# A change to a kernel

A Trainium2 kernel in Tile. Each change is traced through the code before it is run; then its result is given, and at the end why.

## The inputs

From the reference program:

~~~python
kernel_name = 'mk_decoder_preln_d1_seqx_r8_5a46d4'
~~~

The reference program's inputs, by name, type and shape:

~~~text
x: float32 [32, 128, 128]
ctx_1024: float32 [32, 128, 128]
L0_attn_W_attn: float32 [384, 128]
L0_attn_b_attn: float32 [384]
L0_attn_W_proj: float32 [128, 128]
L0_attn_b_proj: float32 [128]
L0_xattn_Wk: float32 [128, 128]
L0_xattn_Wv: float32 [128, 128]
L0_xattn_bv: float32 [128]
L0_xattn_Wq: float32 [128, 128]
L0_xattn_bq: float32 [128]
L0_xattn_Wo: float32 [128, 128]
L0_xattn_bo: float32 [128]
L0_ffn_router_w: float32 [8, 128]
L0_ffn_w_gate: float32 [8, 128, 256]
L0_ffn_w_up: float32 [8, 128, 256]
L0_ffn_w_down: float32 [8, 256, 128]
L0_ffn_sw_gate: float32 [128, 256]
L0_ffn_sw_up: float32 [128, 256]
L0_ffn_sw_down: float32 [256, 128]
L0_ffn_gate_w: float32 [1, 128]
~~~

## The kernel

This version passes the check below. Parts that the changes do not touch are left out, as marked.

~~~python
from contextlib import ExitStack
import concourse.bass as bass
import concourse.tile as tile
from concourse import mybir
from concourse.masks import make_identity
from concourse._compat import with_exitstack
FP = mybir.dt.float32
AF = mybir.ActivationFunctionType
ALU = mybir.AluOpType
AX = mybir.AxisListType
P = 128
NB = 4
NH = 16
HD = 8
# ... lines 15 to 20 stand in the diff
S_BUFS = 3
URGE = 1
class Plan:
    LATE = {"pe": 0.3, "dve": 0.15, "act": 0.25, "pool": 0.2, "sp": 2.0}
    def __init__(self):
        self.items = []
        self.writers, self.readers = {}, {}
        self.pools = {}
        self.t = {}
    def own(self, key, tile_):
# ... lines 31 to 37 stand in the diff
            after.update(self.writers.get(key, ()))
        for key in w:
            after.update(self.readers.get(key, ()))
        for key in w:
            if key in r or self.readers.get(key):
                self.writers[key] = []
                self.readers[key] = []
            self.writers.setdefault(key, []).append(n)
# ... lines 46 to 52 stand in the diff
        then = [[] for _ in items]
        for n, i in enumerate(items):
            for a in i[4]:
                then[a].append(n)
        uses = {}
# ... lines 58 to 60 left out
        at = [0.0] * len(items)
# ... lines 62 to 66 left out
        order = 0
        by_rank = sorted(range(len(items)), key=lambda n: items[n][2])
        out, behind = set(), 0
        while ready:
            best = {}
            while by_rank[behind] in out:
# ... lines 73 to 79 stand in the diff
                    if key in self.pools and key not in taken:
                        group, bufs, _ = self.pools[key]
                        ring = rings.get(group, [])
                        if len(ring) >= bufs:
                            old = ring[len(ring) - bufs]
# ... lines 85 to 91 left out
            picks = []
            for engine, c in best.items():
                first = min(c)[0]
                t, rank, n = min(
                    (x for x in c if x[0] <= first + look), key=lambda x: (x[1], x[2])
# ... lines 97 to 103 stand in the diff
                    rings.setdefault(group, []).append(key)
                    taken.add(key)
                    self.t[key] = make()
            fn()
# ... lines 108 to 114 stand in the diff
            ready.remove(n)
            out.add(n)
            for m in then[n]:
                at[m] = max(at[m], done)
                left[m] -= 1
# ... lines 120 to 125 left out
def kernel_body(
# ... lines 127 to 145 left out
    sw_gate: bass.AP,
    sw_up: bass.AP,
    sw_down: bass.AP,
    rope_q: bass.AP,
    rope_k: bass.AP,
# ... lines 151 to 156 stand in the diff
    B = x.shape[0]
    NCH = B // NB
    TC = NB * P
# ... lines 160 to 180 stand in the diff
    wqkv_sb = load([P, 3 * P], wqkvT, "wqkv", nc.scalar)
    b_col = load([P, 3], b_attn.rearrange("(s p) -> p s", p=P), "bcol", nc.scalar)
    rq_sb = load([P, 4, 4, QB], rope_q, "ropeq", nc.scalar)
    rk_sb = load([P, P], rope_k, "ropek", nc.scalar)
    causal_sb = load([P, QB], causal, "causal", nc.scalar)
    perm_sb = load([P, P], perm, "perm", nc.scalar)
# ... lines 187 to 193 stand in the diff
    wo_sb = load([P, P], woT, "wo")
    bvx_col = load([P, 1], bv.rearrange("(p o) -> p o", o=1), "bvxcol")
# ... lines 196 to 223 stand in the diff
        t = keep.tile([P, NB, 4, 4, QB], FP, tag=f"vbd{n}", name=f"vbd{n}")
        nc.gpsimd.memset(t, 0.0)
        vbds.append(t)
    for n in range(3):
        t = keep.tile([P, 2, WID], FP, tag=f"pr{n}", name=f"pr{n}")
        nc.vector.memset(t, 0.0)
        prs.append(t)
    rank_b = rank_sb.unsqueeze(1).to_broadcast([P, NB, NE])
    def rows(t):
        return t.unsqueeze(1).to_broadcast([P, NB, P])
    att = ExitStack()
    wk = att.enter_context(tc.tile_pool(name="wk", bufs=2))
    sm = att.enter_context(tc.tile_pool(name="sm", bufs=4))
    ps_s = att.enter_context(tc.tile_pool(name="ps_s", bufs=S_BUFS, space=PSUM))
    ps_m = att.enter_context(tc.tile_pool(name="ps_m", bufs=8 - 2 * S_BUFS, space=PSUM))
    def folded(col, w, b_row, nm):
        wide = const.tile([P, P], FP, tag=f"wide_{nm}", name=f"wide_{nm}")
        nc.vector.tensor_copy(wide, col.to_broadcast([P, P]))
        pm = ps_m.tile([P, P], FP, tag="pm", name=f"pm_fold_{nm}")
        nc.tensor.matmul(pm, wide, w, start=True, stop=True)
# ... lines 244 to 246 left out
    bp_sb = folded(b_col[:, 2:3], wproj_sb, bproj_sb, "p")
    box_sb = folded(bvx_col, wo_sb, bo_sb, "o")
    bqs_col = const.tile([P, 1], FP, tag="bqs", name="bqs_col")
    nc.vector.tensor_scalar(bqs_col, bq_col, float(P) ** -0.5, None, ALU.mult)
    plan = Plan()
# ... lines 252 to 259 stand in the diff
        plan.own(("pr", n), prs[n])
    def tiles(pool, tag, bufs, shape):
        def of(*at):
            key = (tag, *at)
            name = "_".join(str(k) for k in key)
            plan.tile(
                key, tag, bufs,
                lambda: pool.tile(shape, FP, tag=tag, name=name, bufs=bufs),
            )
            return key
        return of
    k_st = tiles(sm, "st", 4, [P, NB, 6])
# ... lines 272 to 283 stand in the diff
    k_nm = tiles(sm, "nm", 3, [P, 2, 4])
    k_pT = tiles(sm, "pT", 4, [P, 2, WID])
    k_rd = tiles(wk, "rd", 2, [P, NB * NH])
    k_rx = tiles(wk, "rx", 1, [P, NB * NH, HD])
    k_rt = tiles(wk, "rt", 1, [P, TC])
    k_rT = tiles(wk, "rT", 1, [P, TC])
    k_yT = tiles(wk, "yT", 1, [P, TC])
    k_xk = tiles(wk, "xk", 2, [P, TC])
    k_xv = tiles(wk, "xv", 2, [P, NB, P])
    k_xq = tiles(wk, "xq", 1, [P, TC])
    k_xnm = tiles(sm, "xnm", 2, [P, NB])
    k_xpr = tiles(wk, "xpr", 1, [P, NB, P])
    k_xden = tiles(sm, "xden", 2, [P, NB])
    k_xrd = tiles(sm, "xrd", 2, [P, NB])
    k_xp = tiles(wk, "xp", 1, [P, NB, P])
    k_xpT = tiles(wk, "xpT", 1, [P, TC])
# ... lines 300 to 307 stand in the diff
            for i in range(NB):
                nc.vector.bn_aggr(T[mv][:, i, :], T[st][:, i, :])
        def root():
            nc.gpsimd.tensor_scalar(T[rs], T[mv][:, :, 1], EPS, None, ALU.add)
# ... lines 312 to 318 stand in the diff
            "pool", 1.25, rank + 0.3, root, r=[mv], w=[rs],
        )
# ... lines 321 to 354 stand in the diff
        plan.add(
            "pool", 1.27, rank + 3,
            lambda: nc.gpsimd.tensor_tensor(xs[c], xs[c], rows(bp_sb), ALU.add),
            r=[("x", c)], w=[("x", c)],
# ... lines 359 to 366 stand in the diff
                flat(T[qT]), T[pq], AF.Identity, bias=b_col[:, 0:1], scale=1.0
            ),
            r=[pq], w=[qT],
        )
        qes = []
        for b in range(NB):
            qe = k_qe(c, b)
            qes.append(qe)
            def widen(b=b, qe=qe):
                nc.gpsimd.tensor_tensor(
                    T[qe],
                    T[qT][:, b].rearrange("p (i q) -> p i q", i=4).unsqueeze(2)
                    .to_broadcast([P, 4, 4, QB]),
                    rq_sb,
# ... lines 381 to 388 stand in the diff
                T[kT], T[pk].rearrange("p (b t) -> p b t", b=NB), b_col[:, 1:2],
                rows(rk_sb), ALU.add, ALU.mult,
# ... lines 391 to 398 stand in the diff
            r=[pv], w=[v],
        )
        vb = ("vbd", c % 2)
        for kb in range(4):
            for j in range(4):
                def place(kb=kb, j=j):
# ... lines 405 to 410 left out
    def heads(c, b, h, qkv, n, first):
        qes, kT, vb, den, yr = qkv
        s, nm, pr, pT = k_s(n), k_nm(n), ("pr", n % 3), k_pT(n)
        qe = qes[b]
        def scores():
            for i in range(4):
                for gg in range(2):
                    lo = 32 * (2 * h + gg)
                    nc.tensor.matmul(
                        T[s][:, gg, LAY * i : LAY * i + QB * (i + 1)],
                        T[qe][lo : lo + 32, i].rearrange("p j q -> p (j q)"),
# ... lines 422 to 428 stand in the diff
            for i in range(4):
                nc.vector.tensor_reduce(
                    T[nm][:, :, i], T[s][:, :, LAY * i : LAY * i + QB * (i + 1)], AX.X,
                    ALU.max, negate=True,
# ... lines 433 to 451 left out
        pTs = (first, pT)
        def values():
            for kb in range(4):
                for g in range(4):
                    src = T[pTs[g // 2]][:, g % 2, P * kb : P * kb + QB]
                    if kb < 3:
                        src = bass.AP(
# ... lines 459 to 461 left out
                    nc.tensor.matmul(
                        T[y][32 * g : 32 * g + 32, QB * kb : P],
                        T[vb][:, b, kb, g, :],
                        src,
                        start=(kb == 0),
# ... lines 467 to 473 stand in the diff
        )
    def self_out(c, qkv, rank):
        _, _, _, den, yr = qkv
        rd, rx, rt, rT, yT = k_rd(c), k_rx(c), k_rt(c), k_rT(c), k_yT(c)
# ... lines 478 to 482 left out
        plan.add(
# ... lines 484 to 486 left out
            ),
            r=[rd], w=[rx],
        )
        plan.add(
# ... lines 491 to 497 stand in the diff
            lambda: nc.gpsimd.tensor_tensor(T[yT], flat(T[yr]), T[rT], ALU.mult),
            r=[yr, rT], w=[yT],
        )
        residual(yT, wproj_sb, "o", c, rank)
    def residual(lhsT, w, nm, c, rank):
        po = tokens(lhsT, w, nm, c, rank)
        plan.add(
            "dve", 0.68, rank,
            lambda: nc.vector.tensor_tensor(flat(xs[c]), T[po], flat(xs[c]), ALU.add),
# ... lines 507 to 516 stand in the diff
        )
        return xk, xv
    def cross(c, rank, xk, xv):
        xn = layernorm("x", c, rank)
        plan.add(
            "pool", 1.27, rank + 2,
            lambda: nc.gpsimd.tensor_tensor(xs[c], xs[c], rows(box_sb), ALU.add),
            r=[("x", c)], w=[("x", c)],
# ... lines 525 to 532 stand in the diff
                T[xq], T[pq], AF.Identity, bias=bqs_col, scale=float(P) ** -0.5
            ),
            r=[pq], w=[xq],
        )
        s, nm, pr, den, rd = k_pm("xs", c), k_xnm(c), k_xpr(c), k_xden(c), k_xrd(c)
        def scores():
# ... lines 539 to 545 stand in the diff
            "dve", 0.68, rank + 2,
            lambda: nc.vector.tensor_reduce(T[nm], rows4(T[s]), AX.X, ALU.max, negate=True),
            r=[s], w=[nm],
        )
# ... lines 550 to 560 left out
        xp, xpT, xcT = k_xp(c), k_xpT(c), k_xcT(c)
# ... lines 562 to 569 left out
        pc = k_pm("xc", c)
        def mix():
            for i in range(NB):
                t = slice(i * P, (i + 1) * P)
# ... lines 574 to 607 stand in the diff
            nc.vector.tensor_reduce(T[mx], pl[:, :, 0:NE], AX.X, ALU.max)
# ... lines 609 to 645 stand in the diff
        xkv = context(c, n0 + 2)
        for b in range(NB):
            first = None
            for h in range(2):
# ... lines 650 to 705 stand in the diff
    theta = np.float32(1.0) / np.float32(10000.0) ** (
        np.float32(2.0) * np.arange(0, d // 2, dtype=np.float32) / np.float32(d)
    )
    ang = np.arange(1, T + 1, dtype=np.float32)[:, None] * theta[None, :].astype(np.float32)
    ang = np.concatenate([ang, ang], axis=-1)
    f = (np.cos(ang) + np.sin(ang)).astype(np.float32)
    fT = np.tile(f.T, (NH, 1))
    rope_q = (fT * np.float32(1.0 / np.sqrt(HD))).astype(np.float32)
    own = (np.arange(P)[:, None] % 32) // HD == np.arange(4)[None, :]
    rope_q = np.where(
        own[:, None, :, None], rope_q.reshape(P, 4, 1, QB), np.float32(0.0)
    ).astype(np.float32)
    perm = np.zeros((P, P), np.float32)
    r = np.arange(P)
    perm[r, r // HD % 4 * 32 + r // 32 * HD + r % HD] = 1.0
    big = np.finfo(np.float32)
    causal = np.where(
# ... lines 723 to 731 stand in the diff
    import concourse.bacc as bacc
    from concourse.bass_utils import run_bass_kernel_spmd as run
    a = {k: np.asarray(v) for k, v in inputs.items()}
    pre = "L0_"
# ... lines 736 to 760 left out
    for name, v in arrays.items():
        v = np.ascontiguousarray(v)
        feed[f"in_{name}_dram"] = v
        args.append(
            nc.dram_tensor(
# ... lines 766 to 768 left out
    args.append(nc.dram_tensor("out_0_dram", a["x"].shape, FP, kind="ExternalOutput").ap())
# ... lines 770 to 773 left out
~~~

## The check

Each version is built for the chip and then run in the instruction-level simulator with its race detector on. The run must end, and the outputs must be finite and agree with the reference within bounds. A version can fail by a data race, a semaphore race, a deadlock, NaN or inf, wrong values, a read of memory that it has not written, or a refusal by the build. The simulator fills memory that was never written with NaN and refuses most reads of bytes that still belong to an earlier tile. Tile gives a tile its slot at its first write; tiles of one tag take their slots in the order in which the code first writes them, while other ready work may be reordered; a deadlock over slots is found when the kernel is built.

## Change 1, to the kernel above

~~~diff
--- before.py
+++ after.py
@@ -15,6 +15,12 @@
 NE = 8
 FF = 256
 EPS = 1e-5
+TOP = 2
+CAP = 33 * 128
+SPARE = 7
+TILES = 71
+ROW = 130
+NOWHERE = 8192
 QB = 32
 LAY = 96
 WID = 3 * LAY + P
@@ -31,7 +37,7 @@
         self.t[key] = tile_
     def tile(self, key, group, bufs, make):
         self.pools[key] = (group, bufs, make)
-    def add(self, engine, cost, rank, fn, r=(), w=()):
+    def add(self, engine, cost, rank, fn, r=(), w=(), late=None, claims=()):
         n = len(self.items)
         after = set()
         for key in r:
@@ -46,7 +52,9 @@
         for key in r:
             if key not in w:
                 self.readers.setdefault(key, []).append(n)
-        self.items.append((engine, cost, rank, fn, after, tuple(set(r) | set(w))))
+        late = self.LATE[engine] if late is None else late
+        keys = tuple(sorted(set(r) | set(w) | set(claims), key=str))
+        self.items.append((engine, cost, rank, fn, after, keys, late))
     def emit(self, look=0.25, ahead=7):
         items = self.items
         left = [len(i[4]) for i in items]
@@ -73,7 +81,7 @@
                 behind += 1
             until = items[by_rank[behind]][2] + ahead
             for n in ready:
-                engine, cost, rank, fn, after, keys = items[n]
+                engine, cost, rank, fn, after, keys, late = items[n]
                 t = max(at[n], free.get(engine, 0.0))
                 ok = rank <= until
                 for key in keys:
@@ -97,7 +105,7 @@
                 )
                 picks.append((t, rank, n))
             t, rank, n = min(picks)
-            engine, cost, rank, fn, after, keys = items[n]
+            engine, cost, rank, fn, after, keys, late = items[n]
             for key in keys:
                 if key in self.pools and key not in taken:
                     group, bufs, make = self.pools[key]
@@ -108,7 +116,7 @@
             order += 1
             end = t + cost
             free[engine] = end
-            done = end + self.LATE[engine]
+            done = end + late
             for key in keys:
                 uses[key] -= 1
                 gone[key] = max(gone.get(key, 0.0), done)
@@ -151,6 +159,13 @@
     perm: bass.AP,
     causal: bass.AP,
     rank: bass.AP,
+    part: bass.AP,
+    tri: bass.AP,
+    ids: bass.AP,
+    pad: bass.AP,
+    mine: bass.AP,
+    first: bass.AP,
+    count: bass.AP,
     out: bass.AP,
 ):
     nc = tc.nc
@@ -160,21 +175,16 @@
     PSUM = bass.MemoryType.PSUM
     const = ctx.enter_context(tc.tile_pool(name="const", bufs=1))
     keep = ctx.enter_context(tc.tile_pool(name="keep", bufs=1))
-    xs, cts, xn3s, cws = [], [], [], []
+    xs = []
     for c in range(NCH):
         xs.append(keep.tile([P, NB, P], FP, tag=f"x{c}", name=f"x{c}"))
-        cts.append(keep.tile([P, TC], FP, tag=f"ct{c}", name=f"ct{c}"))
-        xn3s.append(keep.tile([P, TC], FP, tag=f"xn3{c}", name=f"xn3{c}"))
-        cws.append(keep.tile([P, NB, NE], FP, tag=f"cw{c}", name=f"cw{c}"))
     gate_all = keep.tile([P, NCH, NB], FP, tag="gate", name="gate_all")
     def load_chunk(c):
         nc.sync.dma_start(
             out=xs[c], in_=x[c * NB : (c + 1) * NB].rearrange("b t d -> t b d")
         )
-    def load_ctx(c):
-        nc.sync.dma_start(out=cts[c], in_=ctxT[:, c * TC : (c + 1) * TC])
-    def load(shape, src, name, engine=None):
-        t = const.tile(shape, FP, tag=name, name=name)
+    def load(shape, src, name, engine=None, dtype=FP):
+        t = const.tile(shape, dtype, tag=name, name=name)
         (engine or nc.sync).dma_start(out=t, in_=src)
         return t
     load_chunk(0)
@@ -187,7 +197,6 @@
     wproj_sb = load([P, P], wprojT, "wproj", nc.scalar)
     bproj_sb = load([P, P], b_proj.partition_broadcast(P), "bproj", nc.scalar)
     load_chunk(1)
-    load_ctx(0)
     wk_sb = load([P, P], wkT, "wk")
     wv_sb = load([P, P], wvT, "wv")
     wq_sb = load([P, P], wqT, "wq")
@@ -196,28 +205,42 @@
     bo_sb = load([P, P], bo.partition_broadcast(P), "bo")
     bq_col = load([P, 1], bq.rearrange("(p o) -> p o", o=1), "bqcol")
     rw_sb = load([P, NE + 1], rwT, "rw")
+    part_sb = load([P, 2], part, "part")
     rank_sb = load([P, NE], rank.partition_broadcast(P), "rank")
     for c in range(2, NCH):
         load_chunk(c)
-        load_ctx(c - 1)
-    load_ctx(NCH - 1)
-    wg_sb = const.tile([P, NE + 1, FF], FP, tag="wg", name="wg_sb")
-    wu_sb = const.tile([P, NE + 1, FF], FP, tag="wu", name="wu_sb")
+    I32 = mybir.dt.int32
+    U32 = mybir.dt.uint32
+    tri_sb = load([P, P], tri, "tri")
+    ids_sb = load([P, 4 * NCH, TOP], ids, "ids", dtype=I32)
+    mine_sb = load([P, 2, NE], mine, "mine")
+    first_sb = load([P, NE], first.partition_broadcast(P), "first")
+    count_sb = load([P, 72], count.partition_broadcast(P), "count")
+    wgu_sb = const.tile([P, NE + 1, 2, FF], FP, tag="wgu", name="wgu_sb")
     wd_sb = const.tile([P, NE + 1, 2, P], FP, tag="wd", name="wd_sb")
-    nc.sync.dma_start(out=wg_sb[:, :NE, :], in_=w_gate.rearrange("e d f -> d e f"))
-    nc.sync.dma_start(out=wu_sb[:, :NE, :], in_=w_up.rearrange("e d f -> d e f"))
+    nc.sync.dma_start(out=wgu_sb[:, :NE, 0, :], in_=w_gate.rearrange("e d f -> d e f"))
+    nc.sync.dma_start(out=wgu_sb[:, :NE, 1, :], in_=w_up.rearrange("e d f -> d e f"))
     nc.sync.dma_start(
         out=wd_sb[:, :NE], in_=w_down.rearrange("e (k p) d -> p e k d", p=P)
     )
-    nc.sync.dma_start(out=wg_sb[:, NE, :], in_=sw_gate)
-    nc.sync.dma_start(out=wu_sb[:, NE, :], in_=sw_up)
+    nc.sync.dma_start(out=wgu_sb[:, NE, 0, :], in_=sw_gate)
+    nc.sync.dma_start(out=wgu_sb[:, NE, 1, :], in_=sw_up)
     nc.sync.dma_start(
         out=wd_sb[:, NE], in_=sw_down.rearrange("(k p) d -> p k d", p=P)
+    )
+    dram = ctx.enter_context(tc.tile_pool(name="dram", bufs=1, space=bass.MemoryType.DRAM))
+    rows_d = dram.tile([NE * CAP + SPARE * P, ROW], FP, tag="rows", name="rows_d")
+    res_d = dram.tile([TOP * NCH * TC, P], FP, tag="res", name="res_d")
+    nc.sync.dma_start(
+        out=rows_d[NE * CAP :, :].rearrange("(s p) f -> p s f", p=P),
+        in_=pad[:, 0:SPARE, :],
     )
     ident = const.tile([P, P], FP, tag="ident", name="ident")
     make_identity(nc, ident)
     mhalf = const.tile([P, NB], FP, tag="mhalf", name="mhalf")
     nc.gpsimd.memset(mhalf, -0.5)
+    ones_sb = const.tile([P, P], FP, tag="ones", name="ones_sb")
+    nc.gpsimd.memset(ones_sb, 1.0)
     causal_b = causal_sb.unsqueeze(1).unsqueeze(1).to_broadcast([P, 2, 4, QB])
     vbds, prs = [], []
     for n in range(2):
@@ -252,8 +275,6 @@
     T = plan.t
     for c in range(NCH):
         plan.own(("x", c), xs[c])
-        plan.own(("xn3", c), xn3s[c])
-        plan.own(("cw", c), cws[c])
     for n in range(2):
         plan.own(("vbd", n), vbds[n])
     for n in range(3):
@@ -272,12 +293,15 @@
     k_mv = tiles(sm, "mv", 4, [P, NB, 2])
     k_rs = tiles(sm, "rs", 4, [P, NB])
     k_xn = tiles(wk, "xn", 3, [P, NB, P])
+    for c in range(NCH):
+        tiles(wk, "xn3", 4, [P, TC])(c)
     k_xnT = tiles(wk, "xnT", 3, [P, TC])
     k_pm = tiles(ps_m, "pm", 8 - 2 * S_BUFS, [P, TC])
     k_yr = tiles(wk, "yr", 2, [P, NB, P])
     k_s = tiles(ps_s, "s", S_BUFS, [P, 2, 4 * P])
     k_qT = tiles(wk, "qT", 1, [P, NB, P])
-    k_qe = tiles(wk, "qe", 8, [P, 4, 4, QB])
+    k_qe = tiles(wk, "qe", 6, [P, 4, 4, QB])
+    k_ct = tiles(wk, "ct", 2, [P, TC])
     k_kT = tiles(wk, "kT", 2, [P, NB, P])
     k_v = tiles(wk, "v", 1, [P, NB, 4, 4, HD])
     k_den = tiles(wk, "den", 2, [P, NB, 4, 4])
@@ -300,8 +324,10 @@
     k_xcT = tiles(wk, "xcT", 1, [P, TC])
     def flat(t):
         return t.rearrange("p b t -> p (b t)")
-    def layernorm(nm, c, rank):
-        st, mv, rs, xn = k_st(nm, c), k_mv(nm, c), k_rs(nm, c), k_xn(nm, c)
+    def layernorm(nm, c, rank, xn=None, at=None):
+        st, mv, rs = k_st(nm, c), k_mv(nm, c), k_rs(nm, c)
+        xn = xn or k_xn(nm, c)
+        at = at or (lambda: T[xn])
         def stats():
             for i in range(NB):
                 nc.vector.bn_stats(T[st][:, i, :], xs[c][:, i, :])
@@ -312,7 +338,7 @@
             nc.gpsimd.tensor_tensor(T[rs], T[rs], mhalf, ALU.pow)
         def scaled():
             nc.gpsimd.tensor_tensor(
-                T[xn], T[xn], T[rs].unsqueeze(2).to_broadcast([P, NB, P]), ALU.mult
+                at(), at(), T[rs].unsqueeze(2).to_broadcast([P, NB, P]), ALU.mult
             )
         plan.add("dve", 1.5, rank, stats, r=[("x", c)], w=[st, mv])
         plan.add(
@@ -321,34 +347,35 @@
         plan.add(
             "pool", 1.04, rank + 0.3,
             lambda: nc.gpsimd.tensor_tensor(
-                T[xn], xs[c], T[mv][:, :, 0:1].to_broadcast([P, NB, P]), ALU.subtract
+                at(), xs[c], T[mv][:, :, 0:1].to_broadcast([P, NB, P]), ALU.subtract
             ),
             r=[mv, ("x", c)], w=[xn],
         )
         plan.add("pool", 1.04, rank + 0.3, scaled, r=[rs, xn], w=[xn])
         return xn
-    def transposed(src, dst, nm, c, rank):
+    def transposed(src, dst, nm, c, rank, at=None):
         pm = k_pm(nm, c)
+        at = at or (lambda: T[src])
         def turn():
             for i in range(NB):
-                nc.tensor.transpose(T[pm][:, i * P : (i + 1) * P], T[src][:, i, :], ident)
-        plan.add("pe", 0.7, rank, turn, r=[src], w=[pm])
+                nc.tensor.transpose(T[pm][:, i * P : (i + 1) * P], at()[:, i, :], ident)
+        plan.add("pe", 0.7, rank, turn, r=[src], w=[pm], claims=[dst])
         plan.add("act", 0.5, rank, lambda: nc.scalar.copy(T[dst], T[pm]), r=[pm], w=[dst])
-    def product(lhsT, rhs, nm, c, rank):
+    def product(lhsT, rhs, nm, c, rank, *dst):
         pm = k_pm(nm, c)
         plan.add(
             "pe", 1.1, rank,
             lambda: nc.tensor.matmul(T[pm], lhsT, T[rhs], start=True, stop=True),
-            r=[rhs], w=[pm],
+            r=[rhs], w=[pm], claims=dst,
         )
         return pm
-    def tokens(lhsT, rhs, nm, c, rank):
+    def tokens(lhsT, rhs, nm, c, rank, *dst):
         pm = k_pm(nm, c)
         def go():
             for i in range(NB):
                 t = slice(i * P, (i + 1) * P)
                 nc.tensor.matmul(T[pm][:, t], T[lhsT][:, t], rhs, start=True, stop=True)
-        plan.add("pe", 1.1, rank, go, r=[lhsT], w=[pm])
+        plan.add("pe", 1.1, rank, go, r=[lhsT], w=[pm], claims=dst)
         return pm
     def self_qkv(c, rank):
         xn = layernorm("a", c, rank)
@@ -359,8 +386,8 @@
         )
         xnT = k_xnT("a", c)
         transposed(xn, xnT, "ta", c, rank + 1)
-        pq = product(wqkv_sb[:, 0:P], xnT, "q", c, rank + 2)
         qT = k_qT(c)
+        pq = product(wqkv_sb[:, 0:P], xnT, "q", c, rank + 2, qT)
         plan.add(
             "act", 0.5, rank + 2,
             lambda: nc.scalar.activation(
@@ -381,8 +408,8 @@
                     ALU.mult,
                 )
             plan.add("pool", 1.02, rank + 3 + b, widen, r=[qT], w=[qe])
-        pk = product(wqkv_sb[:, P : 2 * P], xnT, "k", c, rank + 2.2)
         kT = k_kT(c)
+        pk = product(wqkv_sb[:, P : 2 * P], xnT, "k", c, rank + 2.2, kT)
         plan.add(
             "dve", 0.68, rank + 2.2,
             lambda: nc.vector.scalar_tensor_tensor(
@@ -391,8 +418,8 @@
             ),
             r=[pk], w=[kT],
         )
-        pv = tokens(xnT, wqkv_sb[:, 2 * P : 3 * P], "v", c, rank + 2.4)
         v = k_v(c)
+        pv = tokens(xnT, wqkv_sb[:, 2 * P : 3 * P], "v", c, rank + 2.4, v)
         plan.add(
             "act", 0.5, rank + 2.4,
             lambda: nc.scalar.copy(T[v].rearrange("p b g j d -> p (b g j d)"), T[pv]),
@@ -422,7 +449,7 @@
                         T[kT][lo : lo + 32, b, 0 : QB * (i + 1)],
                         start=True, stop=True, tile_position=(lo, 0),
                     )
-        plan.add("pe", 0.9, n - URGE, scores, r=[qe, kT], w=[s])
+        plan.add("pe", 0.9, n - URGE, scores, r=[qe, kT], w=[s], claims=[nm, den])
         def maxima():
             diag = T[s].rearrange("p g (i k) -> p g i k", i=4)[:, :, :, 0:QB]
             nc.vector.tensor_tensor(diag, diag, causal_b, ALU.min)
@@ -467,7 +494,7 @@
                         stop=(kb == 3),
                         tile_position=(0, 32 * g),
                     )
-        plan.add("pe", 1.3, n + 0.6 - URGE, values, r=[*pTs, vb], w=[y])
+        plan.add("pe", 1.3, n + 0.6 - URGE, values, r=[*pTs, vb], w=[y], claims=[yr])
         plan.add(
             "act", 0.3, n + 0.6 - URGE, lambda: nc.scalar.copy(T[yr][:, b, :], T[y][:, 0:P]),
             r=[y], w=[yr],
@@ -491,7 +518,7 @@
             "dve", 0.67, rank, lambda: nc.vector.transpose(T[rt], flat(T[rx])),
             r=[rx], w=[rt],
         )
-        pr = product(perm_sb, rt, "rd", c, rank)
+        pr = product(perm_sb, rt, "rd", c, rank, rT)
         plan.add("act", 0.5, rank, lambda: nc.scalar.copy(T[rT], T[pr]), r=[pr], w=[rT])
         plan.add(
             "pool", 1.27, rank,
@@ -507,10 +534,15 @@
             r=[po, ("x", c)], w=[("x", c)],
         )
     def context(c, rank):
-        xk, xv = k_xk(c), k_xv(c)
-        pk = product(wk_sb, ("ct", c), "xk", c, rank)
+        ct, xk, xv = k_ct(c), k_xk(c), k_xv(c)
+        plan.add(
+            "sp", 0.1, rank - 4,
+            lambda: nc.sync.dma_start(out=T[ct], in_=ctxT[:, c * TC : (c + 1) * TC]),
+            w=[ct],
+        )
+        pk = product(wk_sb, ct, "xk", c, rank, xk)
         plan.add("act", 0.5, rank, lambda: nc.scalar.copy(T[xk], T[pk]), r=[pk], w=[xk])
-        pv = tokens(("ct", c), wv_sb, "xv", c, rank + 0.5)
+        pv = tokens(ct, wv_sb, "xv", c, rank + 0.5, xv)
         plan.add(
             "act", 0.5, rank + 0.5, lambda: nc.scalar.copy(flat(T[xv]), T[pv]),
             r=[pv], w=[xv],
@@ -525,8 +557,8 @@
         )
         xnT = k_xnT("x", c)
         transposed(xn, xnT, "tx", c, rank + 1)
-        pq = product(wq_sb, xnT, "xq", c, rank + 1)
         xq = k_xq(c)
+        pq = product(wq_sb, xnT, "xq", c, rank + 1, xq)
         plan.add(
             "act", 0.5, rank + 1,
             lambda: nc.scalar.activation(
@@ -539,7 +571,7 @@
             for i in range(NB):
                 t = slice(i * P, (i + 1) * P)
                 nc.tensor.matmul(T[s][:, t], T[xq][:, t], T[xk][:, t], start=True, stop=True)
-        plan.add("pe", 1.1, rank + 2, scores, r=[xq, xk], w=[s])
+        plan.add("pe", 1.1, rank + 2, scores, r=[xq, xk], w=[s], claims=[nm, pr, den])
         def rows4(t):
             return t.rearrange("p (b k) -> p b k", b=NB)
         plan.add(
@@ -574,34 +606,57 @@
                 nc.tensor.matmul(
                     T[pc][:, t], T[xv][:, i, :], T[xpT][:, t], start=True, stop=True
                 )
-        plan.add("pe", 1.1, rank + 3, mix, r=[xv, xpT], w=[pc])
+        plan.add("pe", 1.1, rank + 3, mix, r=[xv, xpT], w=[pc], claims=[xcT])
         plan.add("act", 0.5, rank + 3, lambda: nc.scalar.copy(T[xcT], T[pc]), r=[pc], w=[xcT])
         residual(xcT, wo_sb, "xo", c, rank + 3)
+    def once(inst, group):
+        tc.declare_no_dep(inst.ins, group=group, reason="distinct rows")
+        tc.add_to_no_dep_group(group, inst.ins)
+    def scatter(dst, index, src, group, bound):
+        once(
+            nc.gpsimd.indirect_dma_start(
+                out=dst, out_offset=bass.IndirectOffsetOnAxis(ap=index, axis=0),
+                in_=src, in_offset=None, bounds_check=bound, oob_is_err=False,
+            ),
+            group,
+        )
+    k_xr = tiles(wk, "xr", 2, [P, NB, TOP, ROW])
+    k_acc = tiles(sm, "acc", 2, [P, NB + 1, NE])
+    all_rows = NE * CAP + SPARE * P
     def route(c, rank):
-        xn = layernorm("f", c, rank)
-        transposed(xn, ("xn3", c), "tf", c, rank + 1)
+        xr = k_xr(c)
+        layernorm("f", c, rank, xn=xr, at=lambda: T[xr][:, :, 0, 0:P])
+        transposed(
+            xr, ("xn3", c), "tf", c, rank + 1, at=lambda: T[xr][:, :, 0, 0:P]
+        )
         pm = k_pm("pl", c)
-        def small(nm, *shape):
-            return tiles(sm, nm, 2, [P, *shape])(c)
+        def small(nm, *shape, dtype=FP):
+            key = (nm, c)
+            plan.tile(
+                key, nm, 2,
+                lambda: sm.tile([P, *shape], dtype, tag=nm, name=f"{nm}_{c}", bufs=2),
+            )
+            return key
         mx, ex, sd, ri, pb = (
             small("rmx", NB), small("rex", NB, NE), small("rsd", NB), small("rri", NB),
             small("rpb", NB, NE),
         )
         rest = small("rrest", NB, NE)
-        parts = [
-            [small(f"{nm}{k}", *shape) for nm, shape in
-             (("rm", [NB]), ("rhit", [NB, NE]), ("rlow", [NB]), ("rone", [NB, NE]))]
-            for k in (1, 2)
-        ]
+        m, hit, low = small("rm", NB), small("rhit", NB, NE), small("rlow", NB)
+        one, any_ = small("rone", TOP, NB, NE), small("rany", NB, NE)
+        at, got = small("rat", NB, NE), small("rgot", TOP, NB, NE)
+        place, index = small("rplace", TOP, NB), small("rindex", TOP, NB, dtype=U32)
         def wide(t):
             return t.unsqueeze(2).to_broadcast([P, NB, NE])
+        def both(t):
+            return t.unsqueeze(1).to_broadcast([P, TOP, NB, NE])
         def logits():
             for i in range(NB):
                 nc.tensor.matmul(
                     T[pm][:, i * (NE + 1) : (i + 1) * (NE + 1)],
-                    xn3s[c][:, i * P : (i + 1) * P], rw_sb, start=True, stop=True,
+                    T["xn3", c][:, i * P : (i + 1) * P], rw_sb, start=True, stop=True,
                 )
-        plan.add("pe", 1.2, rank + 1, logits, r=[("xn3", c)], w=[pm])
+        plan.add("pe", 1.2, rank + 1, logits, r=[("xn3", c)], w=[pm], claims=[mx, ex])
         def shifted():
             pl = T[pm][:, 0 : NB * (NE + 1)].rearrange("p (b e) -> p b e", b=NB)
             nc.vector.tensor_copy(gate_all[:, c, :], pl[:, :, NE])
@@ -609,37 +664,107 @@
             nc.vector.tensor_tensor(T[ex], pl[:, :, 0:NE], wide(T[mx]), ALU.subtract)
         plan.add("dve", 0.55, rank + 1, shifted, r=[pm], w=[mx, ex, ("gate", c)])
         plan.add(
+            "act", 0.2, rank + 2,
+            lambda: nc.scalar.activation(gate_all[:, c, :], gate_all[:, c, :], AF.Tanh, scale=0.5),
+            r=[("gate", c)], w=[("gate", c)],
+        )
+        plan.add(
+            "pool", 0.2, rank + 2.5,
+            lambda: nc.gpsimd.tensor_scalar(
+                gate_all[:, c, :], gate_all[:, c, :], 1.0, 0.25, ALU.add, ALU.mult
+            ),
+            r=[("gate", c)], w=[("gate", c)],
+        )
+        plan.add(
             "act", 0.25, rank + 1, lambda: nc.scalar.activation(T[ex], T[ex], AF.Exp),
             r=[ex], w=[ex],
         )
-        def first_max(p, keys):
-            m, hit, low, one = (T[k] for k in keys)
-            nc.vector.tensor_reduce(m, p, AX.X, ALU.max)
-            nc.vector.tensor_tensor(hit, p, wide(m), ALU.is_equal)
-            nc.vector.tensor_tensor(hit, hit, rank_b, ALU.mult)
-            nc.vector.tensor_reduce(low, hit, AX.X, ALU.max)
-            nc.vector.tensor_tensor(one, hit, wide(low), ALU.is_equal)
-            return one
+        def first_max(p, k):
+            nc.vector.tensor_reduce(T[m], p, AX.X, ALU.max)
+            nc.vector.tensor_tensor(T[hit], p, wide(T[m]), ALU.is_equal)
+            nc.vector.tensor_tensor(T[hit], T[hit], rank_b, ALU.mult)
+            nc.vector.tensor_reduce(T[low], T[hit], AX.X, ALU.max)
+            nc.vector.tensor_tensor(T[one][:, k], T[hit], wide(T[low]), ALU.is_equal)
         def best():
             nc.vector.tensor_reduce(T[sd], T[ex], AX.X, ALU.add)
             nc.vector.reciprocal(T[ri], T[sd])
             nc.vector.tensor_tensor(T[pb], T[ex], wide(T[ri]), ALU.mult)
-            first_max(T[pb], parts[0])
-        plan.add("dve", 1.4, rank + 2, best, r=[ex], w=[sd, ri, pb, *parts[0]])
+            first_max(T[pb], 0)
+        plan.add("dve", 1.4, rank + 2, best, r=[ex], w=[sd, ri, pb, m, hit, low, one])
         def second():
-            one1 = T[parts[0][3]]
             nc.vector.scalar_tensor_tensor(
-                T[rest], one1, -2.0, T[pb], ALU.mult, ALU.add
-            )
-            one2 = first_max(T[rest], parts[1])
-            nc.vector.tensor_tensor(one1, one1, one2, ALU.add)
-            nc.vector.tensor_tensor(cws[c], T[pb], one1, ALU.mult)
-        plan.add(
-            "dve", 1.4, rank + 2, second, r=[pb, *parts[0]],
-            w=[rest, *parts[1], parts[0][3], ("cw", c)],
-        )
-    for c in range(NCH):
-        plan.own(("ct", c), cts[c])
+                T[rest], T[one][:, 0], -2.0, T[pb], ALU.mult, ALU.add
+            )
+            first_max(T[rest], 1)
+            nc.vector.tensor_tensor(T[any_], T[one][:, 0], T[one][:, 1], ALU.add)
+        plan.add(
+            "dve", 1.2, rank + 2, second, r=[pb, one],
+            w=[rest, m, hit, low, one, any_],
+        )
+        acc = k_acc(c)
+        prev = k_acc(c - 1) if c else None
+        def sums():
+            if prev:
+                nc.gpsimd.tensor_copy(T[acc][:, 0, :], T[prev][:, NB, :])
+            else:
+                nc.gpsimd.memset(T[acc][:, 0, :], 0.0)
+            for i in range(NB):
+                nc.gpsimd.tensor_tensor(
+                    T[acc][:, i + 1, :], T[acc][:, i, :], T[any_][:, i, :], ALU.add
+                )
+        plan.add(
+            "pool", 1.2, rank + 2, sums, r=[any_] + ([prev] if prev else []), w=[acc]
+        )
+        pr = k_pm("pr", c)
+        def ranks():
+            o = T[pr][:, 0 : NB * NE]
+            nc.tensor.matmul(
+                o, tri_sb, T[any_].rearrange("p b e -> p (b e)"), start=True, stop=False
+            )
+            nc.tensor.matmul(
+                o, ones_sb, T[acc][:, 0:NB, :].rearrange("p b e -> p (b e)"),
+                start=False, stop=True,
+            )
+        plan.add("pe", 0.5, rank + 2, ranks, r=[any_, acc], w=[pr], claims=[at, got, place, index])
+        def weights():
+            nc.vector.tensor_tensor(T[got], T[one], both(T[pb]), ALU.mult)
+            nc.vector.tensor_reduce(
+                T[xr][:, :, :, P].rearrange("p b s -> p s b"), T[got], AX.X, ALU.add
+            )
+        plan.add("dve", 0.4, rank + 3, weights, r=[one, pb], w=[got, xr])
+        def places():
+            nc.vector.tensor_tensor(
+                T[at], T[pr][:, 0 : NB * NE].rearrange("p (b e) -> p b e", b=NB),
+                first_sb.unsqueeze(1).to_broadcast([P, NB, NE]), ALU.add,
+            )
+            nc.vector.tensor_tensor(T[got], T[one], both(T[at]), ALU.mult)
+            nc.vector.tensor_reduce(T[place], T[got], AX.X, ALU.add)
+            nc.vector.tensor_copy(T[index], T[place])
+        plan.add("dve", 0.75, rank + 3, places, r=[pr, one, got], w=[at, got, place, index])
+        plan.add(
+            "act", 0.5, rank + 2,
+            lambda: nc.scalar.copy(T[xr][:, :, 1, 0:P], T[xr][:, :, 0, 0:P]),
+            r=[("xn", c), xr], w=[("xn", c, 1)],
+        )
+        plan.add(
+            "pool", 0.25, rank + 2,
+            lambda: nc.gpsimd.tensor_copy(
+                T[xr][:, :, :, ROW - 1].bitcast(I32), ids_sb[:, NB * c : NB * c + NB, :]
+            ),
+            r=[xr], w=[("xn", c, 2)],
+        )
+        for i in range(NB):
+            for k in range(TOP):
+                def send(i=i, k=k):
+                    scatter(
+                        rows_d, T[index][:, k, i : i + 1], T[xr][:, i, k, :], "rows",
+                        all_rows - 1,
+                    )
+                plan.add(
+                    "pool", 1.1, rank + 4, send,
+                    r=[xr, index, ("xn", c, 1), ("xn", c, 2)], w=["rows"], late=2.5,
+                )
+        return acc
     for c in range(NCH):
         n0 = c * NB * 2
         qkv = self_qkv(c, n0 - 8)
@@ -650,56 +775,244 @@
                 first = heads(c, b, h, qkv, n0 + 2 * b + h, first)
         self_out(c, qkv, n0 + 8)
         cross(c, n0 + 9, *xkv)
-        route(c, n0 + 13)
+        last = route(c, n0 + 13)
+    END = 2 * NB * NCH
+    def one_tile(nm, shape, dtype=FP):
+        plan.tile((nm,), nm, 1, lambda: sm.tile(shape, dtype, tag=nm, name=nm, bufs=1))
+        return (nm,)
+    ncnt, nk = one_tile("ncnt", [P, NE]), one_tile("nk", [P, NE])
+    ncmp = one_tile("ncmp", [P, NE], I32)
+    nincl, zero = one_tile("nincl", [P, NE]), one_tile("zero", [P, NE])
+    npad, ipad = one_tile("npad", [P, 2, NE]), one_tile("ipad", [P, 2], I32)
+    nown = one_tile("nown", [P, 2])
+    tcmp = one_tile("tcmp", [P, 72, NE])
+    te, tt = one_tile("te", [P, 72]), one_tile("tt", [P, 72])
+    ei, oi = one_tile("ei", [P, 72], I32), one_tile("oi", [P, 72], I32)
+    pn = k_pm("n", 0)
+    plan.add(
+        "pe", 0.4, END + 1,
+        lambda: nc.tensor.matmul(
+            T[pn][:, 0:NE], ones_sb, T[last][:, NB, :], start=True, stop=True
+        ),
+        r=[last], w=[pn], claims=[ncnt],
+    )
+    def behind():
+        nc.vector.tensor_copy(T[ncnt], T[pn][:, 0:NE])
+        nc.vector.tensor_tensor(
+            T[npad], T[ncnt].unsqueeze(1).to_broadcast([P, 2, NE]), mine_sb, ALU.mult
+        )
+        nc.vector.tensor_reduce(T[nown], T[npad], AX.X, ALU.add)
+        nc.vector.tensor_tensor(T[ipad], T[nown], part_sb, ALU.add)
+        nc.vector.tensor_scalar(
+            T[ipad][:, 0:1], T[ipad][:, 0:1], 3, None, ALU.logical_shift_right
+        )
+    plan.add("dve", 0.9, END + 1, behind, r=[pn], w=[ncnt, npad, nown, ipad])
+    def table():
+        b72 = [P, 72, NE]
+        nc.vector.tensor_scalar(T[ncmp], T[ncnt], float(P - 1), None, ALU.add)
+        nc.vector.tensor_scalar(T[ncmp], T[ncmp], 7, None, ALU.logical_shift_right)
+        nc.vector.tensor_copy(T[nk], T[ncmp])
+        nc.vector.memset(T[zero], 0.0)
+        nc.vector.tensor_tensor_scan(T[nincl], T[nk], T[zero], 0.0, ALU.add, ALU.add)
+        nc.vector.tensor_tensor(
+            T[tcmp], T[nincl].unsqueeze(1).to_broadcast(b72),
+            count_sb.unsqueeze(2).to_broadcast(b72), ALU.is_le,
+        )
+        nc.vector.tensor_reduce(T[te], T[tcmp], AX.X, ALU.add)
+        nc.vector.tensor_tensor(
+            T[tcmp], T[tcmp], T[nk].unsqueeze(1).to_broadcast(b72), ALU.mult
+        )
+        nc.vector.tensor_reduce(T[tt], T[tcmp], AX.X, ALU.add)
+        nc.vector.tensor_tensor(T[tt], count_sb, T[tt], ALU.subtract)
+        nc.vector.tensor_scalar(T[tt], T[tt], float(P), None, ALU.mult)
+        nc.vector.scalar_tensor_tensor(T[tt], T[te], float(CAP), T[tt], ALU.mult, ALU.add)
+        nc.vector.tensor_copy(T[oi], T[tt])
+        nc.vector.tensor_scalar(T[te], T[te], float(NE - 1), None, ALU.min)
+        nc.vector.tensor_copy(T[ei], T[te])
+    plan.add(
+        "dve", 6.5, END + 8.5, table, r=[ncnt],
+        w=[ncmp, nk, zero, nincl, tcmp, te, tt, oi, ei],
+    )
+    pad_sb = k_xr("pad")
+    plan.add(
+        "sp", 0.1, END + 4,
+        lambda: nc.sync.dma_start(out=T[pad_sb].rearrange("p b k f -> p (b k) f"), in_=pad),
+        r=[("xn3", NCH - 1)], w=[pad_sb],
+    )
+    def fill():
+        scatter(rows_d, T[ipad][:, 1:2].bitcast(U32), T[pad_sb][:, 0, 0, :], "rows", all_rows - 1)
+        scatter(
+            rows_d.rearrange("(n s) f -> n (s f)", s=8), T[ipad][:, 0:1].bitcast(U32),
+            T[pad_sb].rearrange("p b k f -> p (b k f)"), "rows", all_rows // 8 - 1,
+        )
+    plan.add("pool", 2.2, END + 9.2, fill, r=[ipad, pad_sb], w=["rows"], late=2.5)
+    k_h = tiles(wk, "h", 2, [P, TC])
+    def swish(th, gu, out):
+        g, u = gu
+        nc.vector.scalar_tensor_tensor(out, th, 1.0, g, ALU.add, ALU.mult)
+        nc.vector.tensor_tensor(out, out, u, ALU.mult)
+    def shared(c, rank):
+        hs = [k_h(c, 0), k_h(c, 1)]
+        for k in range(2):
+            s, h = k_s("h", c, k), hs[k]
+            f = slice(k * P, (k + 1) * P)
+            def into(s=s, f=f):
+                for m in range(2):
+                    nc.tensor.matmul(
+                        T[s][:, m, :], wgu_sb[:, NE, m, f], T["xn3", c], start=True, stop=True
+                    )
+            plan.add("pe", 1.75, rank, into, r=[("xn3", c)], w=[s], claims=[h])
+            plan.add(
+                "act", 0.5, rank,
+                lambda s=s, h=h: nc.scalar.activation(T[h], T[s][:, 0, :], AF.Tanh, scale=0.5),
+                r=[s], w=[h],
+            )
+            plan.add(
+                "dve", 1.36, rank,
+                lambda s=s, h=h: swish(T[h], (T[s][:, 0, :], T[s][:, 1, :]), T[h]),
+                r=[s, h], w=[h],
+            )
+        po = k_pm("so", c)
+        def out_of():
+            for i in range(NB):
+                for k in range(2):
+                    nc.tensor.matmul(
+                        T[po][:, i * P : (i + 1) * P], T[hs[k]][:, i * P : (i + 1) * P],
+                        wd_sb[:, NE, k, :], start=(k == 0), stop=(k == 1),
+                    )
+        plan.add("pe", 1.8, rank + 0.5, out_of, r=[*hs, ("gate", c)], w=[po])
+        def onto():
+            for i in range(NB):
+                nc.vector.scalar_tensor_tensor(
+                    xs[c][:, i, :], T[po][:, i * P : (i + 1) * P],
+                    gate_all[:, c, i : i + 1], xs[c][:, i, :], ALU.mult, ALU.add,
+                )
+        plan.add("dve", 1.35, rank + 0.5, onto, r=[po, ("gate", c), ("x", c)], w=[("x", c)])
+    for c in range(NCH):
+        shared(c, 8 * c + 32 if c < 4 else END + (2 + c if c < 6 else 62 + 9 * (c - 6)))
+    k_xt = tiles(sm, "xt", 10, [P, ROW])
+    k_xe = tiles(sm, "xe", 4, [P, P])
+    k_te = tiles(sm, "te_", 4, [P, FF])
+    k_hT = tiles(sm, "hT", 3, [P, FF])
+    k_ye = tiles(sm, "ye", 4, [P, P])
+    from_sp, from_pe = {}, {}
+    def registers(engine, into, tab, n, most):
+        _, got = nc.values_load_multi_w_load_instructions(
+            T[tab][0:1, n : n + 4], engines=[engine], min_val=0, max_val=most,
+            skip_runtime_bounds_check_because="the table's entries are bounded by how it is made",
+        )
+        for k in range(4):
+            into[n + k] = got[k]
+    def expert(i, rank):
+        if i % 4 == 0:
+            plan.add(
+                "sp", 0.5, rank - 6,
+                lambda: registers(
+                    mybir.EngineType.SP, from_sp, oi, i, NE * CAP + (SPARE - 1) * P
+                ),
+                r=[oi], w=[("sp", i)],
+            )
+            plan.add(
+                "pe", 0.4, rank - 1,
+                lambda: registers(mybir.EngineType.PE, from_pe, ei, i, NE - 1),
+                r=[ei], w=[("pe", i)],
+            )
+        xt, xe, h, hT, y = k_xt(i), k_xe(i), k_te(i), k_hT(i), k_ye(i)
+        q = i - i % 4
+        plan.add(
+            "sp", 0.3, rank - 6,
+            lambda: nc.sync.dma_start(out=T[xt], in_=rows_d[bass.ds(from_sp[i], P), :]),
+            r=["rows", ("sp", q)], w=[xt],
+        )
+        px, s, half = k_pm("px", i), k_s("e", i // 2), i % 2
+        bank = ("bank", i)
+        plan.add(
+            "pe", 0.15, rank - 0.5,
+            lambda: nc.tensor.transpose(T[px][:, 0:P], T[xt][:, 0:P], ident),
+            r=[xt], w=[px], claims=[xe],
+        )
+        plan.add(
+            "act", 0.25, rank - 0.5, lambda: nc.scalar.copy(T[xe], T[px][:, 0:P]),
+            r=[px], w=[xe],
+        )
+        def into():
+            nc.tensor.matmul(
+                T[s][:, half, :], T[xe],
+                wgu_sb[:, bass.ds(from_pe[i], 1), :, :].rearrange("p e m f -> p (e m f)"),
+                start=True, stop=True,
+            )
+        plan.add("pe", 0.88, rank, into, r=[xe, ("pe", q)], w=[bank], claims=[s, h, hT, y])
+        plan.add(
+            "act", 0.35, rank,
+            lambda: nc.scalar.activation(T[h], T[s][:, half, 0:FF], AF.Tanh, scale=0.5),
+            r=[bank], w=[h], claims=[s],
+        )
+        plan.add(
+            "dve", 0.82, rank,
+            lambda: swish(T[h], (T[s][:, half, 0:FF], T[s][:, half, FF:]), T[h]),
+            r=[bank, h], w=[h], claims=[s],
+        )
+        def turn():
+            for k in range(2):
+                nc.tensor.transpose(
+                    T[s][:, half, k * P : (k + 1) * P], T[h][:, k * P : (k + 1) * P], ident
+                )
+        plan.add("pe", 0.3, rank + 0.5, turn, r=[h, bank], w=[bank], claims=[s])
+        plan.add(
+            "act", 0.33, rank + 0.5, lambda: nc.scalar.copy(T[hT], T[s][:, half, 0:FF]),
+            r=[bank], w=[hT], claims=[s],
+        )
+        def out_of():
+            for k in range(2):
+                nc.tensor.matmul(
+                    T[s][:, half, FF : FF + P], T[hT][:, k * P : (k + 1) * P],
+                    wd_sb[:, bass.ds(from_pe[i], 1), k, :].rearrange("p e d -> p (e d)"),
+                    start=(k == 0), stop=(k == 1),
+                )
+        plan.add("pe", 0.45, rank + 0.7, out_of, r=[hT, ("pe", q), bank], w=[bank], claims=[s])
+        plan.add(
+            "dve", 0.3, rank + 0.7,
+            lambda: nc.vector.tensor_scalar(
+                T[y], T[s][:, half, FF : FF + P], T[xt][:, P : P + 1], 0.5, ALU.mult, ALU.mult
+            ),
+            r=[bank, xt], w=[y], claims=[s],
+        )
+        plan.add(
+            "pool", 1.1, rank + 0.7,
+            lambda: scatter(
+                res_d, T[xt][:, ROW - 1 : ROW].bitcast(U32), T[y], "res", NOWHERE - 1
+            ),
+            r=[y, xt], w=["res"], late=2.5,
+        )
+    for i in range(TILES):
+        expert(i, END + 10 + i)
+    for c in range(NCH):
+        rank = END + 10 + TILES + 1 + c
+        for k in range(TOP):
+            z = k_xn("z", c, k)
+            at = k * NCH * TC + c * TC
+            plan.add(
+                "sp", 0.1, rank,
+                lambda z=z, at=at: nc.sync.dma_start(
+                    out=T[z], in_=res_d[at : at + TC, :].rearrange("(b t) d -> t b d", t=P)
+                ),
+                r=["res"], w=[z], late=3.0,
+            )
+            plan.add(
+                "dve", 0.6, rank,
+                lambda z=z, c=c: nc.vector.tensor_tensor(xs[c], xs[c], T[z], ALU.add),
+                r=[z, ("x", c)], w=[("x", c)],
+            )
+        plan.add(
+            "sp", 0.1, rank + 0.5,
+            lambda c=c: nc.sync.dma_start(
+                out=out[c * NB : (c + 1) * NB].rearrange("b t d -> t b d"), in_=xs[c]
+            ),
+            r=[("x", c)],
+        )
     with tc.manual_schedule():
         plan.emit()
     att.close()
-    hp = ctx.enter_context(tc.tile_pool(name="hp", bufs=3))
-    ps_g = ctx.enter_context(tc.tile_pool(name="ps_g", bufs=3, space=PSUM))
-    ps_u = ctx.enter_context(tc.tile_pool(name="ps_u", bufs=3, space=PSUM))
-    ps_o = ctx.enter_context(tc.tile_pool(name="ps_o", bufs=2, space=PSUM))
-    nc.scalar.activation(gate_all, gate_all, AF.Sigmoid)
-    def expert_in(c, e):
-        h = hp.tile([P, 2, TC], FP, tag="h", name=f"h_{c}_{e}")
-        for k in range(2):
-            f = slice(k * P, (k + 1) * P)
-            pg = ps_g.tile([P, TC], FP, tag="pg", name=f"pg_{c}_{e}_{k}")
-            nc.tensor.matmul(pg, wg_sb[:, e, f], xn3s[c], start=True, stop=True)
-            pu = ps_u.tile([P, TC], FP, tag="pu", name=f"pu_{c}_{e}_{k}")
-            nc.tensor.matmul(pu, wu_sb[:, e, f], xn3s[c], start=True, stop=True)
-            sg = hp.tile([P, TC], FP, tag="sg", name=f"sg_{c}_{e}_{k}")
-            nc.scalar.activation(sg, pg, AF.Silu)
-            nc.vector.tensor_tensor(h[:, k, :], sg, pu, ALU.mult)
-        return h
-    def expert_out(c, e, h):
-        xt = xs[c]
-        po = ps_o.tile([P, NB, P], FP, tag="po", name=f"po_{c}_{e}")
-        for i in range(NB):
-            for k in range(2):
-                nc.tensor.matmul(
-                    po[:, i, :],
-                    h[:, k, i * P : (i + 1) * P],
-                    wd_sb[:, e, k, :],
-                    start=(k == 0),
-                    stop=(k == 1),
-                )
-        for i in range(NB):
-            w = cws[c][:, i, e : e + 1] if e < NE else gate_all[:, c, i : i + 1]
-            nc.vector.scalar_tensor_tensor(
-                xt[:, i, :], po[:, i, :], w, xt[:, i, :], ALU.mult, ALU.add
-            )
-        if e == NE:
-            nc.sync.dma_start(
-                out=out[c * NB : (c + 1) * NB].rearrange("b t d -> t b d"), in_=xt
-            )
-    pending = None
-    for c in range(NCH):
-        for e in range(NE + 1):
-            h = expert_in(c, e)
-            if pending is not None:
-                expert_out(*pending)
-            pending = (c, e, h)
-    expert_out(*pending)
 def _constants():
     import numpy as np
     T, d = P, HD
@@ -723,9 +1036,23 @@
         np.arange(QB)[None, :] <= r[:, None] % QB, big.max, big.min
     ).astype(np.float32)
     rank = np.arange(NE, 0, -1).astype(np.float32)
+    n = np.arange(P)
+    tri = (n[:, None] < n[None, :]).astype(np.float32)
+    ids = (n[:, None, None] + P * np.arange(32)[None, :, None]
+           + 4096 * np.arange(TOP)[None, None, :]).astype(np.int32)
+    pad = np.zeros((P, 8, ROW), np.float32)
+    pad[:, :, ROW - 1] = (NOWHERE + n[:, None]).astype(np.int32).view(np.float32)
+    each = np.stack([n // 16, n // 8], axis=1)
+    mine = (each[:, :, None] == np.arange(NE)).astype(np.float32)
+    part = np.stack(
+        [n // 16 * CAP + n % 16 * 8 + 7, np.where(n < 64, n // 8 * CAP + n % 8, 1 << 20)], axis=1
+    ).astype(np.float32)
+    first = (CAP * np.arange(NE)).astype(np.float32)
+    count = np.arange(72).astype(np.float32)
     return {
-        "rope_q": rope_q, "rope_k": fT, "perm": perm, "causal": causal,
-        "rank": rank,
+        "rope_q": rope_q, "rope_k": fT, "perm": perm, "causal": causal, "rank": rank,
+        "part": part, "tri": tri, "ids": ids, "pad": pad, "mine": mine,
+        "first": first, "count": count,
     }
 def kernel(**inputs):
     import numpy as np
~~~

### Trace

1. Hunks in order.
- Constants `TOP`, `CAP=4224`, `SPARE=7`, `TILES=71`, `ROW=130`, `NOWHERE=8192`; `Plan.add` gains `late` and `claims`.
- Seven new inputs. `cts`, `xn3s`, `cws` leave `keep`; `wgu_sb` merges gate and up weights; DRAM tiles `rows_d` and `res_d`; spare rows filled by an SP DMA.
- `wk` tags: `xn3` 4, `ct` 2, `qe` 8→6, `xr` 2, `h` 2. Helpers get `at` and `claims`.
- `scatter`/`once`: indirect DMAs in no-dependency groups "rows" and "res".
- `route`: top-2 masks, prefix counts, scatter of token rows.
- Tail: counts, padding scatters (`fill`), tile table, `shared`, 71 `expert` tiles in `ps_s` halves, gather and store. The dense expert phase with `hp`, `ps_g`, `ps_u`, `ps_o` is removed.

2. Sizes. `ids` spans 32 blocks, so NCH=8, TC=512, END=64. `res_d` has 8192 rows and its bound is `NOWHERE - 1`=8191. Pad ids 8192+p exceed it and are skipped. `rows_d` has 33792+896=34688 rows, or 4336 groups of 8.

3. Does SBUF hold? Bytes per partition, small tiles padded to 32.
- keep: 16384+128+16384+9984=42880.
- const: 40480, of which `wgu` 18432 and `wd` 9216; 1024 is assumed for the results of `folded`, whose lines are left out.
- wk: 39 slots×2048=79872, `den` 512, `rd` 512, `xr` 8320: 89216.
- sm: `pT` 13312, older small tags 928, `acc` 320, route tags 3008, single tiles 3744, `xt` 5440, `xe` 2048, `te_` 4096, `hT` 3072, `ye` 2048: 38016.
- Total 210592 against about 208 KiB=212992, the usable size in the Trainium skill, "SBUF — State Buffer". About 2400 bytes remain, so it fits narrowly.

4. Is every byte of `xr` written before `send`? Columns 0:128 of k=0 come from `layernorm` through `at()`, and those of k=1 from the ACT copy. Column 128 comes from `weights`, column 129 from the `ids_sb` copy. `send` reads `xr`, `index`, `("xn", c, 1)` and `("xn", c, 2)`, so it is emitted after all four writers.

5. Row positions. `tri[k,m]=k<m` gives the count of earlier partitions. `ones_sb` against `acc[:, 0:NB]` adds earlier blocks and chunks, with `acc[:,0]` copied from `prev[:, NB]` or zeroed for c=0. The pair uses `start=True` then `start=False` on one output. Adding `first` yields e·4224+rank, so expert e with count n fills rows 0..n−1 of its region once each. Token scatters really are distinct.

6. Tile table. `nk`=(n+127)>>7. The counts sum to 8192, so Σnk lies in 64..71. `te` counts experts with `nincl ≤ i`. For i past the total, `te`=8 and the offset is 33792+(i−Σnk)·128, at most 6·128, which lies inside the 7 spare tiles written by the SP DMA. The last `registers` call reads columns 68:72 of 72.

7. Is the tail of each expert's last tile padded? For p<64, `ipad[:,1]`=e·4224+n+p%8 covers rows n..n+7. `ipad[:,0]`=(e·4224+n+8·(p%16)+7)>>3 covers 128 rows from ceil8(n). At n=4096 this ends at 4224, inside the region. Partitions 64 and above carry 1<<20 and are skipped. No unwritten row is loaded into `xt`.

8. Do the two scatters in `fill` touch the same rows?
- n=1024: the first writes 1024..1031 and the second starts at 1024, so 8 rows are shared.
- n=1027: the first writes 1027..1034 and the second starts at 1032, so 3 rows are shared.
- n=1025: row 1032 is shared.
- With r=n%8 the overlap is r rows, or 8 when r=0, so it is never empty for any expert.
Both calls pass through `once(..., "rows")`, whose `declare_no_dep(..., reason="distinct rows")` removes the write-after-write edge, and no printed line puts a wait between them. The Trainium skill, "DMA: Bandwidth & Descriptors", states that two DMAs through one engine or queue are not ordered and that only the completion semaphore orders them. The bytes are nearly equal: zeros, and ids above the bound from different partitions. Values therefore survive, but these are two unordered writes to the same DRAM bytes on every input. How the detector treats a declared group is not printed.

9. Can the plan stall?
- `xn3` (4 slots): chunk 4 at rank 46 needs `shared(0)` at 32; chunk 7 at 70 needs `shared(3)` at 56.
- The count matmul at rank 65 sets `until`=72 and needs `acc(7)` at 71, which is allowed.
- The `pad_sb` load at 68 reads `("xn3", 7)`, so it follows `xr(7)` in the ring and takes the slot of `xr(6)`, whose sends are at rank 65.
- `shared(6)` and `shared(7)` at 126 and 135 hold slots nobody else wants.
The ring test lines are left out; the printed ranks show no cycle.

10. Expert PSUM. `s` is [P,2,512] fp32, one bank per `half`. `into` writes 512 columns. `turn` reads `h` after `swish` has consumed the bank. `out_of` writes 256:384 after the `hT` copy, with `start=(k == 0)`. Each `swish` instruction has one PSUM input, and no GpSimd operation or DMA names PSUM. Whether the builder accepts the register-offset moving operand `bass.ds(from_pe[i], 1)` cannot be read from these lines.

11. Arithmetic. `swish` gives (tanh(g/2)+1)·g·u = 2·silu(g)·u. Routed output is multiplied by the weight and 0.5. The gate is (tanh+1)·0.25 = sigmoid/2, which cancels the factor 2 for the shared expert. Id = t+128·block+4096·k matches `at = k * NCH * TC + c * TC` with `(b t)`. All 8192 rows of `res_d` are written once, and `z` reads `"res"` after all 71 scatters in the plan. The removed phase held only Tile-generated waits, and the store now reads `("x", c)` after `onto` and both adds.

12. Weighing. Values, coverage, PSUM use and plan ranks close, and SBUF fits by a small margin. The one fault present on every schedule is step 8: two padding scatters, declared independent, overlapping in `rows_d`. A build refusal over space or dynamic operands would come earlier but is only possible, not shown. If the detector excuses declared groups the version passes, since the overlapping data is harmless. The forecast is a data race on `rows_d` in `fill`.

Verdict before the run: it fails with a data race (chance of passing: 42 in 100).

### Result

The version failed with a data race.

~~~text
RaceCondition: Single-core race (core 0)
WRITE(rows_d_134) without proper synchronization with prior op WRITE(rows_d_134) that updates DMASW0_49 to 128, but this WRITE only waited on DMASW0_49 >= 112. Both are SDMA packets (numbered per (queue, engine) ring, over the whole run, in the order their producers registered them): prior is packet #56 on SWDGE queue 0 (qPoolDynamic) engine 0; current is packet #57 on SWDGE queue 0 (qPoolDynamic) engine 0: same ring (engine 0), but no packet from #56 up to (not including) #57 carries DMB or WB, and a bit on the later packet itself orders nothing before it. Remedy: DMB or WB on the earlier pac [cut]
Prior Instruction I-4641 :  PL DMACopy wait:S[DVE_49]>=880 out=[dt.float32@rows_d_134_set:[[130, 34688], [1, 130]]] in=[dt.float32@xr_pad_4568_set:[[1040, 128], [1, 130]], dt.uint32@ipad_4627_set+1:[[2, 128], [1, 1]], R[Pool_val_34687_4639]] queue=qPoolDynamic mode=Copy oob_is_err=False cce_op=AluOpType.bypass single_packet=False ant_dge_precooked=False  update:S[DMASW0_49]+=16
Current Instruction I-4644 :  PL DMACopy wait:S[DVE_49]>=881 out=[dt.float32@rows_d_134_set:[[1040, 4336], [1, 1040]]] in=[dt.float32@xr_pad_4568_set:[[1040, 128], [1, 1040]], dt.uint32@ipad_4627_set:[[2, 128], [1, 1]], R[Pool_val_4335_4642]] queue=qPoolDynamic mode=Copy oob_is_err=False cce_op=AluOpType.bypass single_packet=False ant_dge_precooked=False  update:S[DMASW1_49]+=16
~~~

## Trying a fix

Step 8 found this. The prior write, packet #56 (I-4641, `ipad` column 1), raises DMASW0_49 to 128; the current write, packet #57 (I-4644, 4336 groups of eight rows), waits only for 112. The remedy text is cut. Only the second padding scatter must leave the no-dependency group.

~~~diff
--- before.py
+++ after.py
@@ -842,7 +842,9 @@
     def fill():
         scatter(rows_d, T[ipad][:, 1:2].bitcast(U32), T[pad_sb][:, 0, 0, :], "rows", all_rows - 1)
-        scatter(
-            rows_d.rearrange("(n s) f -> n (s f)", s=8), T[ipad][:, 0:1].bitcast(U32),
-            T[pad_sb].rearrange("p b k f -> p (b k f)"), "rows", all_rows // 8 - 1,
+        nc.gpsimd.indirect_dma_start(
+            out=rows_d.rearrange("(n s) f -> n (s f)", s=8),
+            out_offset=bass.IndirectOffsetOnAxis(ap=T[ipad][:, 0:1].bitcast(U32), axis=0),
+            in_=T[pad_sb].rearrange("p b k f -> p (b k f)"), in_offset=None,
+            bounds_check=all_rows // 8 - 1, oob_is_err=False,
         )
     plan.add("pool", 2.2, END + 9.2, fill, r=[ipad, pad_sb], w=["rows"], late=2.5)
~~~

As an ordinary write to `rows_d`, the second padding scatter should wait for the first one's full completion count, so the shared rows are written in order. It also waits for earlier token scatters, and token scatters emitted after `fill` may wait for it; those waits form no cycle. No tile or count changes. The main risk is the expert phase, which the race may have hidden, and how a group behaves around an ordinary write. Chance of passing: 68 in 100.

The patched version passed the check.

The pass confirms the added order and shows no second fault behind the race; the patched version was not run on a chip. The patch leaves the shared rows and orders the two writes to them. It adds more order than needed: as an ordinary write over all of `rows_d`, the second scatter also waits for earlier token scatters. "Only the second padding scatter must leave the no-dependency group" is too strong: index arithmetic around `part` and `ipad` that makes the ranges disjoint would also do.

## Why change 1 failed

The rule is in the Trainium skill, "DMA: Bandwidth & Descriptors": two DMAs are not ordered even on one queue and engine, and the order that a kernel author has is a wait for the first one's completion semaphore. Before the change the printed lines hold no scatter and declare no write independent; Tile generated the waits.

By the code only the checker objects: both writers store zeros and an id of 8192 + p, above the bound 8191 whichever lands (chip not run).

The trace in hindsight. The forecast before the first run was right, and step 8 decided it. The message settles that step's doubt: the detector does not excuse a declared group.

The runs also show that the build accepted the SBUF total of step 3, the plan of step 9 and the `bass.ds(from_pe[i], 1)` operand of step 10. Step 3 assumed 1024 bytes for `folded`, step 9 rested on the left-out ring test, and step 10 left builder behaviour open. The patched version's pass supports steps 6, 7 and 11 for the inputs that were run.

To carry over. Where scatters into one DRAM tile are declared independent, compute each one's row range from its index arithmetic for every value that the index can take, here every remainder of the rounding, zero included. Confirm that the ranges are disjoint even when the data written is interchangeable, or leave the later write ordered.
